# Merging the router's logits and the turn-back of the normalised rows into one matmul over an identity-plus-gate operand, and rescheduling the row scatter

A Trainium2 kernel in Tile, reviewed for correctness before it was run.

## The reference

~~~python
import numpy as np
import jax
import jax.numpy as jnp
def _softmax(x, axis=-1):
    return jax.nn.softmax(x, axis=axis)
def _gelu(x):
    return jax.nn.gelu(x, approximate=True)
def _silu(x):
    return jax.nn.silu(x)
def _sigmoid(x):
    return jax.nn.sigmoid(x)
def _layernorm(x, axis=-1, eps=1e-05):
    m = jnp.mean(x, axis=axis, keepdims=True)
    v = jnp.var(x, axis=axis, keepdims=True)
    return (x - m) / jnp.sqrt(v + eps)
def _scatter_add(tgt, idx, src, axis=0):
    return tgt.at[idx].add(src)
def _segment_sum(src, seg, n):
    return jax.ops.segment_sum(src, seg, n)
kernel_name = 'mk_adaln_d1_jaxref_r8_e8062f'
def setup_inputs(seed: int=0):
    np.random.seed(seed)
    _w = jnp.asarray
    def _L0_attn_setup():
        import jax, jax.numpy as jnp
        import numpy as np
        H = 16
        W = 32
        D_MODEL = 128
        D_FF = 512
        EPS = 1e-05
        def _layernorm(x, g, b):
            mu = jnp.mean(x, axis=-1, keepdims=True)
            var = jnp.mean(jnp.square(x - mu), axis=-1, keepdims=True)
            return (x - mu) * jax.lax.rsqrt(var + EPS) * g + b
        def _sliding_attn(q, k, v, w):
            B, Hh, S, d = q.shape
            nc = S // w
            qc = q.reshape(B, Hh, nc, w, d)
            kp = jnp.pad(k, ((0, 0), (0, 0), (w, w), (0, 0)))
            vp = jnp.pad(v, ((0, 0), (0, 0), (w, w), (0, 0)))
            idx = (jnp.arange(nc) * w)[:, None] + jnp.arange(3 * w)[None, :]
            kc = kp[:, :, idx, :]
            vc = vp[:, :, idx, :]
            scores = jnp.einsum('bhcqd,bhckd->bhcqk', qc, kc)
            q_pos = jnp.arange(nc)[:, None, None] * w + jnp.arange(w)[None, :, None]
            k_pos = jnp.arange(nc)[:, None, None] * w - w + jnp.arange(3 * w)[None, None, :]
            rel = k_pos - q_pos
            valid = (jnp.abs(rel) <= w) & (k_pos >= 0) & (k_pos < S)
            scores = jnp.where(valid[None, None], scores, jnp.float32(-1000000000.0))
            p = jax.nn.softmax(scores, axis=-1)
            out = jnp.einsum('bhcqk,bhckd->bhcqd', p, vc)
            return out.reshape(B, Hh, S, d)
        key = jax.random.key(seed)
        ks = jax.random.split(key, 8)
        B, S = (2, 512)
        src = jax.random.normal(ks[0], (B, S, D_MODEL), dtype=jnp.float32)
        ln1_g = jnp.ones((D_MODEL,), jnp.float32)
        ln1_b = jnp.zeros((D_MODEL,), jnp.float32)
        ln2_g = jnp.ones((D_MODEL,), jnp.float32)
        ln2_b = jnp.zeros((D_MODEL,), jnp.float32)
        W1 = jax.random.normal(ks[1], (D_MODEL, D_FF), jnp.float32) * 0.02
        b1 = jnp.zeros((D_FF,), jnp.float32)
        W2 = jax.random.normal(ks[2], (D_FF, D_MODEL), jnp.float32) * 0.02
        b2 = jnp.zeros((D_MODEL,), jnp.float32)
        return {'src': src, 'ln1_g': ln1_g, 'ln1_b': ln1_b, 'ln2_g': ln2_g, 'ln2_b': ln2_b, 'W1': W1, 'b1': b1, 'W2': W2, 'b2': b2}
    _L0_attn_in = _L0_attn_setup()
    def _L0_ffn_setup():
        import jax, jax.numpy as jnp
        import numpy as np
        TOP_K = 2
        def _ffn(x, w1, b1, w2, b2):
            h = jax.nn.gelu(x @ w1.T + b1, approximate=False)
            return h @ w2.T + b2
        key = jax.random.key(seed)
        ks = jax.random.split(key, 10)
        D, F, E = (128, 512, 8)
        s = 0.02
        return {'x': jax.random.normal(ks[0], (2, 512, D), dtype=jnp.float32), 'gate_w': jax.random.normal(ks[1], (E, D), dtype=jnp.float32) * s, 'w1': jax.random.normal(ks[2], (E, F, D), dtype=jnp.float32) * s, 'b1': jax.random.normal(ks[3], (E, F), dtype=jnp.float32) * s, 'w2': jax.random.normal(ks[4], (E, D, F), dtype=jnp.float32) * s, 'b2': jax.random.normal(ks[5], (E, D), dtype=jnp.float32) * s, 'sw1': jax.random.normal(ks[6], (F, D), dtype=jnp.float32) * s, 'sb1': jax.random.normal(ks[7], (F,), dtype=jnp.float32) * s, 'sw2': jax.random.normal(ks[8], (D, F), dtype=jnp.float32) * s, 'sb2': jax.random.normal(ks[9], (D,), dtype=jnp.float32) * s}
    _L0_ffn_in = _L0_ffn_setup()
    _L0_c = _w((lambda *s: np.random.randn(*s).astype(np.float32) * 0.05)(4, 128))
    _L0_wmod = _w((lambda *s: np.random.randn(*s).astype(np.float32) * 0.05)(128, 6 * 128) * 128 ** (-0.5))
    _d = {'L0_attn_src': _L0_attn_in['src'], 'L0_attn_ln1_g': _L0_attn_in['ln1_g'], 'L0_attn_ln1_b': _L0_attn_in['ln1_b'], 'L0_attn_ln2_g': _L0_attn_in['ln2_g'], 'L0_attn_ln2_b': _L0_attn_in['ln2_b'], 'L0_attn_W1': _L0_attn_in['W1'], 'L0_attn_b1': _L0_attn_in['b1'], 'L0_attn_W2': _L0_attn_in['W2'], 'L0_attn_b2': _L0_attn_in['b2'], 'L0_ffn_gate_w': _L0_ffn_in['gate_w'], 'L0_ffn_w1': _L0_ffn_in['w1'], 'L0_ffn_b1': _L0_ffn_in['b1'], 'L0_ffn_w2': _L0_ffn_in['w2'], 'L0_ffn_b2': _L0_ffn_in['b2'], 'L0_ffn_sw1': _L0_ffn_in['sw1'], 'L0_ffn_sb1': _L0_ffn_in['sb1'], 'L0_ffn_sw2': _L0_ffn_in['sw2'], 'L0_ffn_sb2': _L0_ffn_in['sb2'], 'L0_c': _L0_c, 'L0_wmod': _L0_wmod}
    _x0 = _d['L0_attn_src']
    _d['L0_attn_src'] = jax.random.normal(jax.random.fold_in(jax.random.key(seed), 1), (4, 1024, 128), dtype=_x0.dtype)
    del _x0
    return _d
def reference(L0_attn_src, L0_attn_ln1_g, L0_attn_ln1_b, L0_attn_ln2_g, L0_attn_ln2_b, L0_attn_W1, L0_attn_b1, L0_attn_W2, L0_attn_b2, L0_ffn_gate_w, L0_ffn_w1, L0_ffn_b1, L0_ffn_w2, L0_ffn_b2, L0_ffn_sw1, L0_ffn_sb1, L0_ffn_sw2, L0_ffn_sb2, L0_c, L0_wmod):
    def _L0_attn_ref(src, ln1_g, ln1_b, ln2_g, ln2_b, W1, b1, W2, b2):
        import jax, jax.numpy as jnp
        import numpy as np
        H = 16
        W = 32
        D_MODEL = 128
        D_FF = 512
        EPS = 1e-05
        def _layernorm(x, g, b):
            mu = jnp.mean(x, axis=-1, keepdims=True)
            var = jnp.mean(jnp.square(x - mu), axis=-1, keepdims=True)
            return (x - mu) * jax.lax.rsqrt(var + EPS) * g + b
        def _sliding_attn(q, k, v, w):
            B, Hh, S, d = q.shape
            nc = S // w
            qc = q.reshape(B, Hh, nc, w, d)
            kp = jnp.pad(k, ((0, 0), (0, 0), (w, w), (0, 0)))
            vp = jnp.pad(v, ((0, 0), (0, 0), (w, w), (0, 0)))
            idx = (jnp.arange(nc) * w)[:, None] + jnp.arange(3 * w)[None, :]
            kc = kp[:, :, idx, :]
            vc = vp[:, :, idx, :]
            scores = jnp.einsum('bhcqd,bhckd->bhcqk', qc, kc)
            q_pos = jnp.arange(nc)[:, None, None] * w + jnp.arange(w)[None, :, None]
            k_pos = jnp.arange(nc)[:, None, None] * w - w + jnp.arange(3 * w)[None, None, :]
            rel = k_pos - q_pos
            valid = (jnp.abs(rel) <= w) & (k_pos >= 0) & (k_pos < S)
            scores = jnp.where(valid[None, None], scores, jnp.float32(-1000000000.0))
            p = jax.nn.softmax(scores, axis=-1)
            out = jnp.einsum('bhcqk,bhckd->bhcqd', p, vc)
            return out.reshape(B, Hh, S, d)
        B, S, _ = src.shape
        d_head = D_MODEL // H
        qkv = src.reshape(B, S, H, d_head).transpose(0, 2, 1, 3)
        attn = _sliding_attn(qkv, qkv, qkv, W)
        attn = attn.transpose(0, 2, 1, 3).reshape(B, S, D_MODEL)
        x = _layernorm(src + attn, ln1_g, ln1_b)
        ff = jnp.maximum(x @ W1 + b1, 0.0) @ W2 + b2
        return _layernorm(x + ff, ln2_g, ln2_b)
    def _L0_ffn_ref(x, gate_w, w1, b1, w2, b2, sw1, sb1, sw2, sb2):
        import jax, jax.numpy as jnp
        import numpy as np
        TOP_K = 2
        def _ffn(x, w1, b1, w2, b2):
            h = jax.nn.gelu(x @ w1.T + b1, approximate=False)
            return h @ w2.T + b2
        B, S, D = x.shape
        E = gate_w.shape[0]
        xt = x.reshape(-1, D)
        scores = jax.nn.softmax(xt @ gate_w.T, axis=-1)
        topk_w, topk_idx = jax.lax.top_k(scores, TOP_K)
        out = jnp.zeros_like(xt)
        for e in range(E):
            we = jnp.sum(jnp.where(topk_idx == e, topk_w, 0.0), axis=-1)
            out = out + we[:, None] * _ffn(xt, w1[e], b1[e], w2[e], b2[e])
        out = out + _ffn(xt, sw1, sb1, sw2, sb2)
        return out.reshape(B, S, D)
    x = L0_attn_src
    mod = (_silu(L0_c) @ L0_wmod).reshape(L0_c.shape[0], 6, 1, -1)
    sa, ca, ga, sb, cb, gb = (mod[:, 0], mod[:, 1], mod[:, 2], mod[:, 3], mod[:, 4], mod[:, 5])
    ga = (2 * (ga >= 0) - 1) * jnp.maximum(jnp.abs(ga), 0.25)
    gb = (2 * (gb >= 0) - 1) * jnp.maximum(jnp.abs(gb), 0.25)
    h = _layernorm(x, axis=-1) * (1 + ca) + sa
    x = x + ga * _L0_attn_ref(h, L0_attn_ln1_g, L0_attn_ln1_b, L0_attn_ln2_g, L0_attn_ln2_b, L0_attn_W1, L0_attn_b1, L0_attn_W2, L0_attn_b2)
    h = _layernorm(x, axis=-1) * (1 + cb) + sb
    x = x + gb * _L0_ffn_ref(h, L0_ffn_gate_w, L0_ffn_w1, L0_ffn_b1, L0_ffn_w2, L0_ffn_b2, L0_ffn_sw1, L0_ffn_sb1, L0_ffn_sw2, L0_ffn_sb2)
    return x
_drawn_inputs = setup_inputs
def setup_inputs(seed=0):
    import zlib
    import numpy as np
    out = dict(_drawn_inputs(seed))
    spreads = {'L0_attn_ln1_g': (1.0, 0.2),
     'L0_attn_ln1_b': (0.0, 0.322),
     'L0_attn_ln2_g': (1.0, 0.2),
     'L0_attn_ln2_b': (0.0, 0.288),
     'L0_attn_b1': (0.0, 0.8),
     'L0_attn_b2': (0.0, 0.3)}
    factors = {'L0_attn_W1': 3.68,
     'L0_attn_W2': 2.909,
     'L0_ffn_gate_w': 8.0,
     'L0_ffn_w1': 8.0,
     'L0_ffn_b1': 8.0,
     'L0_ffn_w2': 8.0,
     'L0_ffn_b2': 22.552,
     'L0_ffn_sw1': 4.408,
     'L0_ffn_sb1': 8.0,
     'L0_ffn_sw2': 4.303,
     'L0_ffn_sb2': 8.0}
    for name, (base, spread) in spreads.items():
        noise = np.random.default_rng([zlib.crc32(name.encode()), seed]).standard_normal(out[name].shape)
        drawn = base * np.exp(spread * noise) if base else spread * noise
        out[name] = jnp.asarray(drawn.astype(out[name].dtype))
    for name, factor in factors.items():
        out[name] = (out[name] * factor).astype(out[name].dtype)
    return out
~~~

## The kernel before

This version passed the check below.

Parts that the change does not touch are left out, as marked.

~~~python
from contextlib import ExitStack
import concourse.bass as bass
import concourse.tile as tile
from concourse import mybir
from concourse._compat import with_exitstack
from concourse.masks import make_identity
F32 = mybir.dt.float32
BF16 = mybir.dt.bfloat16
I32 = mybir.dt.int32
AF = mybir.ActivationFunctionType
ALU = mybir.AluOpType
AX = mybir.AxisListType
P = 128
D = 128
B, S = 4, 1024
H, DH = 16, 8
W = 32
QT_N = 64
F = 512
NF = F // P
E = 8
BT = 4
GR = 256
SOON = 5
NSOON = (2 * 512 * SOON - E * (GR - 1)) // GR
REST = 2 * 4096 - NSOON * GR
NBIG = (REST // P - E) // 2
NSMALL = REST // P + E - 1 - 2 * NBIG
NLATE = NBIG + NSMALL
NG = NSOON + NLATE
LIST = 4096 + GR
ROWS = E * LIST + E * GR
WROW = F + NF * D + NF
TPB = S // P
NT = B * TPB
NBLK = NT // BT
LATE = NBLK - 3
EPS = 1e-5
MASKED = -1e9
# ... lines 40 to 58 left out
):
    nc = tc.nc
    cp = ctx.enter_context(tc.tile_pool(name="const", bufs=1))
    def const(name, shape, dtype=F32):
        return cp.tile(shape, dtype, tag=name, name=name)
    one = ctx.enter_context(tc.tile_pool(name="one", bufs=1))
    two = ctx.enter_context(tc.tile_pool(name="two", bufs=2))
    small = ctx.enter_context(tc.tile_pool(name="small", bufs=3))
# ... lines 67 to 69 left out
    def load_x(b, half):
        t0 = b * TPB + half * BT
        nc.sync.dma_start(xr[:, t0 : t0 + BT, :], x_v[b][:, half * BT : (half + 1) * BT, :])
    load_x(0, 0)
    ct = two.tile([P, B], F32, tag="yg", name="ct", bufs=3)
    nc.sync.dma_start(ct, c_t)
    wm = two.tile([P, 6 * D], F32, tag="ex", name="wm", bufs=3)
# ... lines 77 to 83 left out
    psb = ctx.enter_context(tc.tile_pool(name="psb", bufs=3, space=bass.MemoryType.PSUM))
    pss = ctx.enter_context(tc.tile_pool(name="pss", bufs=1, space=bass.MemoryType.PSUM))
    shared_bank = ctx.enter_context(tc.tile_pool(name="psq", bufs=1, space=bass.MemoryType.PSUM)).tile(
# ... lines 87 to 93 left out
    )
    def bank(name, shape=None):
        return pss.tile(shape or [P, 512], F32, tag="bank", name=name)
    def bcast(v, n=BT):
        return v.unsqueeze(1).to_broadcast([P, n, D])
    ones_p = const("ones_p", [P, P], BF16)
    tri_p = const("tri_p", [P, P], BF16)
    nc.vector.memset(ones_p, 1.0)
    def warm(n):
        for k in range(n):
            nc.tensor.matmul(
                shared_bank, lhsT=ones_p, rhs=ones_p.unsqueeze(1).to_broadcast([P, BT, P]),
                start=True, stop=True,
            )
    warm(14)
    ident = const("ident", [P, P])
    make_identity(nc, ident)
    sc = const("sc", [P, B])
    nc.scalar.activation(sc, ct, AF.Silu)
    scb = one.tile([P, BT * P], F32, tag="x1t", name="scb").rearrange("p (b q) -> p b q", q=P)
    nc.vector.tensor_copy(scb, sc.unsqueeze(2).to_broadcast([P, B, P]))
    nhalf = const("nhalf", [P, BT])
    nc.gpsimd.memset(nhalf, -0.5)
    identb = const("identb", [P, P], BF16)
    nc.vector.tensor_copy(identb, ident)
    blk = const("blk", [P, 4])
    nc.vector.tensor_reduce(
        blk, ident.rearrange("p (g j d) -> p j g d", j=4, d=DH), AX.XY, ALU.max
    )
    SUB, PARTS, SPAN = 16, 3, 3 * W
    RQ = SUB + PARTS
# ... lines 125 to 142 left out
    DV = DH + 1
# ... lines 144 to 149 left out
    hot = two.tile([P, SUB], F32, tag="yg", name="hot", bufs=3)
    nc.vector.tensor_reduce(hot, ident.rearrange("p (b r) -> p r b", r=SUB), AX.X, ALU.max)
    h2t = const("h2t", [P, NT * P])
    SETS = 8
    lists = tc.dram_tile([ROWS, D + 2], F32, name="lists")
# ... lines 155 to 157 left out
    blanks = [
        two.tile([P, SETS, D + 2], F32, tag="wg", name=f"blank{k}", bufs=4) for k in range(3)
# ... lines 160 to 164 left out
    def make_lists():
# ... lines 166 to 170 left out
        nc.gpsimd.iota(
            list_of, pattern=[[LIST, E]], base=0, channel_multiplier=0,
            allow_small_or_imprecise_dtypes=True,
        )
        nc.gpsimd.iota(
            place_of, pattern=[[2 * BT * P, NBLK], [1, BT]], base=0, channel_multiplier=2 * BT,
            allow_small_or_imprecise_dtypes=True,
        )
    def clear_lists(e):
# ... lines 180 to 184 left out
        r0 = min(e, E) * LIST + max(e - E, 0) * SETS * P
        end = r0 + (LIST if e < E else SETS * P)
        while r0 < end:
            n = min(SETS, (end - r0) // P)
# ... lines 189 to 195 left out
    g1 = const("g1", [P, D])
    nc.sync.dma_start(g1, ln1_g.partition_broadcast(P))
    b1f = const("b1f", [P, D])
    nc.sync.dma_start(b1f, ln1_b.partition_broadcast(P))
    fb2 = two.tile([P, D], F32, tag="xt", name="fb2")
    nc.sync.dma_start(fb2, ffb2.partition_broadcast(P))
    gb2 = two.tile([P, 2, D], F32, tag="yg", name="gb2", bufs=3)
    nc.sync.dma_start(gb2[:, 0, :], ln2_g.partition_broadcast(P))
    nc.sync.dma_start(gb2[:, 1, :], ln2_b.partition_broadcast(P))
    f1 = const("f1", [P, F])
    nc.sync.dma_start(f1, ffw1)
    f2 = const("f2", [P, NF, D])
    nc.sync.dma_start(f2, ffw2.rearrange("(c p) d -> p c d", p=P))
    fb1 = const("fb1", [P, NF])
    nc.sync.dma_start(fb1, ffb1)
    gate = const("gate", [P, E])
    nc.sync.dma_start(gate, gate_t)
    for b in range(1, B):
        load_x(b, 0)
        load_x(b, 1)
    b2e = const("b2e", [E + 1, D])
    nc.sync.dma_start(b2e, b2)
    ws = const("ws", [P, WROW])
    nc.sync.dma_start(ws, wcat[E * P : (E + 1) * P, :])
    to_groups(far)
    stats = {}
    BY_SCALAR = "b"
    def measure(src, tag):
        st = small.tile([P, BT, 6], F32, tag="st", name=f"st_{tag}")
        mv = small.tile([P, BT, 2], F32, tag="mv", name=f"mv_{tag}")
        rs = small.tile([P, BT], F32, tag="rs", name=f"rs_{tag}")
# ... lines 227 to 233 left out
        if tag[0] in BY_SCALAR:
            nm = small.tile([P, BT], F32, tag="nmean", name=f"nm_{tag}")
# ... lines 236 to 250 left out
    def wide_bank(name):
        return psb.tile([P, 2, 512], F32, tag="big", name=name)[:, 0, :]
    def turned(dst, src, scale, shift, name, space=bank):
        pt = space(name)
        for t in range(BT):
            nc.tensor.transpose(pt[:, t * P : (t + 1) * P], src[:, t, :], ident)
        nc.scalar.activation(dst, pt, AF.Identity, bias=shift, scale=scale)
    modt = const("modt", [P, 4, B])
    mod = const("mod", [P, B, 3, D])
    early = one.tile([P, NF * BT * P], F32, tag="hf", name="early")
    early = early.rearrange("p (s b a d) -> p s b a d", s=2, b=B, d=D)
    raw, signs = early[:, 0, :, :, :], early[:, 1, :, :, :]
    def modulation_columns():
        pm = bank("pmt")
        for k, a in enumerate((0, 1, 3, 4)):
            nc.tensor.matmul(
                pm[:, k * B : (k + 1) * B], lhsT=wm[:, a * D : (a + 1) * D], rhs=sc,
                start=True, stop=True,
            )
        pm = pm[:, 0 : 4 * B].rearrange("p (k b) -> p k b", b=B)
# ... lines 271 to 273 left out
    def modulation_rows():
        pm = psb.tile([P, B, 2, D], F32, tag="big", name="pmr")
        for b in range(B):
            for k, a in enumerate((2, 5)):
                nc.tensor.matmul(
                    pm[:, b, k, :], lhsT=scb[:, b, :], rhs=wm[:, a * D : (a + 1) * D],
                    start=True, stop=True, skip_group_check=True,
                )
        return pm
# ... lines 283 to 299 left out
    def half_of(b, half):
        t0 = b * TPB + half * BT
        return xr[:, t0 : t0 + BT, :]
    def measure_x(b, half):
        measure(half_of(b, half), f"a{b}_{half}")
    def apply_x(b, half):
        if (b, half) == (0, 1):
            n4 = two.tile([P, BT, D], F32, tag="y", name="n4_0_1")
        else:
            n4 = one.tile([P, BT, D], F32, tag="n4", name=f"n4_{b}_{half}")
        apply(n4, half_of(b, half), f"a{b}_{half}")
        normed[b, half] = n4
    def keys(b, half):
        if half == 0:
            heads[b] = (
                two.tile([P, S], F32, tag="kt", name=f"kt{b}"),
                two.tile([P, 4, S], F32, tag="ks", name=f"ks{b}"),
                two.tile([P, 2 * TPB - 2, H // 2, 3, DV], F32, tag="win", name=f"win{b}"),
            )
        kt, ks, _ = heads[b]
        cols = slice(half * BT * P, (half + 1) * BT * P)
        turned(
            kt[:, cols], normed.pop((b, half)), modt[:, 1, b : b + 1], modt[:, 0, b : b + 1],
            f"pk{b}_{half}",
        )
    def spread_keys(b, half, j):
        kt, ks, _ = heads[b]
        cols = slice(half * BT * P, (half + 1) * BT * P)
        if j < 2:
            nc.vector.tensor_scalar(ks[:, j, cols], kt[:, cols], blk[:, j : j + 1], None, ALU.mult)
        else:
            nc.scalar.activation(ks[:, j, cols], kt[:, cols], AF.Copy, scale=blk[:, j : j + 1])
    def make_v(b, half):
        v9 = v9s[b % 2]
        kt = heads[b][0]
        pt = bank(f"pv{b}_{half}")
        for t in range(BT):
            cols = slice((half * BT + t) * P, (half * BT + t + 1) * P)
            nc.tensor.transpose(pt[:, t * P : (t + 1) * P], kt[:, cols], ident)
        pt = pt.rearrange("p (t h s d) -> p t h s d", h=H // 2, s=2, d=DH)
        for s in range(2):
            nc.scalar.copy(
                v9[:, half * BT : (half + 1) * BT, :, 2 * s, 0:DH], pt[:, :, :, s, :]
            )
        if half:
# ... lines 345 to 356 left out
    def scores(i):
        b, t = divmod(i, TPB)
        kt, ks, _ = heads[b]
        ps = [psb.tile([P, 2, 512], F32, tag="big", name=f"s_{i}_{gp}") for gp in range(2)]
        heads_of = lambda g: ps[g // 2][:, g % 2, 0 : 4 * SPAN].rearrange("p (j k) -> p j k", k=SPAN)
        tiles = []
        for c in range(4):
            q0 = t * P + c * W
            k0 = min(max(q0 - W, 0), S - SPAN)
            for g in range(4):
                rows = slice(W * g, W * (g + 1))
                tiles.append((heads_of(g)[W * c : W * (c + 1), :, :], rows, q0, k0))
        for to, rows, q0, k0 in tiles:
            u = (q0 - k0) // W
            mark = nc.tensor.matmul(
                to, lhsT=identb[rows, rows],
                rhs=near[rows, u, :].unsqueeze(1).to_broadcast([W, 4, SPAN]),
                start=True, stop=False, skip_group_check=True,
            )
        small_done["s", i] = mark
        for to, rows, q0, k0 in tiles:
            nc.tensor.matmul(
                to, lhsT=kt[rows, q0 : q0 + W], rhs=ks[rows, :, k0 : k0 + SPAN],
                start=False, stop=True, skip_group_check=True,
            )
        scored[i] = ps
        spare[i] = ps[0][:, :, 4 * SPAN : 512]
    def peaks(i):
        nm = small.tile([P, H], F32, tag="nm", name=f"nm{i}")
        ps = scored.pop(i)
        for gp in range(2):
            nc.vector.tensor_reduce(
                nm[:, 8 * gp : 8 * gp + 8].rearrange("p (g j) -> p g j", g=2),
                ps[gp][:, :, 0 : 4 * SPAN].rearrange("p g (j k) -> p g j k", k=SPAN),
                AX.X, ALU.max, negate=True,
            )
        maxes[i] = nm
    small_done, scored, maxes, spare = {}, {}, {}, {}
    def parts_of(i):
        nm = maxes.pop(i)
        parts = npads[i % 2].rearrange("p j (g r) -> p r g j", r=32)[:, SUB:RQ, :, :]
        rest = small.tile([P, H], F32, tag="rest", name=f"rest{i}")
# ... lines 399 to 405 left out
    def maxima(i):
        if i + 1 < NT:
            pq = spare.pop(i + 1)
        else:
            pq = psb.tile([P, 2, 512], F32, tag="big", name="pq")[:, :, 4 * SPAN : 512]
        pq = pq.bitcast(BF16)
        for j in range(4):
            half = slice(j % 2 * P, (j % 2 + 1) * P)
            nc.tensor.transpose(pq[:, j // 2, half], npads[i % 2][:, j, :], identb)
        nqs[i] = two.tile([P, 4, P], BF16, tag="nq", name=f"nq{i}")
        nc.scalar.copy(nqs[i].rearrange("p (a j) q -> p a (j q)", a=2), pq)
    def exponentials(i):
        b, t = divmod(i, TPB)
        kt, ks, _ = heads[b]
        nq = nqs.pop(i)
        ps = [psb.tile([P, 2, 4, 2, QT_N], F32, tag="big", name=f"st_{i}_{gp}") for gp in range(2)]
        both = offset(t, 0) == offset(t, 1)
        for qi in range(1 if both else 2):
            mine = slice(0, 2) if both else slice(qi, qi + 1)
            for k in range(QT_N // SUB):
                w, sub = 2 * offset(t, qi) + k, slice(SUB * k, SUB * (k + 1))
                for g in range(4):
                    rows = slice(32 * g, 32 * g + RQ)
                    mark = nc.tensor.matmul(
                        ps[g // 2][:, g % 2, :, mine, sub],
                        lhsT=far[rows, w, :],
                        rhs=nq.rearrange("p j (a q) -> p j a q", a=2)[rows, :, mine, sub],
                        start=k == 0 and qi == 0, stop=False, skip_group_check=True,
                    )
        small_done["e", i] = mark
        for qi in range(2):
            q0, k0 = t * P + qi * QT_N, window(t, qi)
            for g in range(4):
                rows = slice(32 * g, 32 * (g + 1))
                nc.tensor.matmul(
                    ps[g // 2][:, g % 2, :, qi, :],
                    lhsT=kt[rows, k0 : k0 + P], rhs=ks[rows, :, q0 : q0 + QT_N],
                    start=False, stop=True, skip_group_check=True,
                )
        exps[i] = ps
    def evaluate(i, gp):
        ex = two.tile([P, 2, 4, 2, QT_N], F32, tag="ex", name=f"ex_{i}_{gp}", bufs=3)
# ... lines 448 to 450 left out
    def values(i):
# ... lines 452 to 454 left out
        for r in range(2):
            for qi in range(2):
                w = 2 * t + qi
                edge = w == 0 or w == 2 * TPB - 1
                v = v9[:, t, :, :, :] if edge else win[:, w - 1, :, :, :]
                for s in (1, 0):
                    for c in range(4):
                        h = 8 * r + 2 * c + s
                        own = v[:, h // 2, s : 2 * s + 1, :].rearrange("p s d -> p (s d)")
                        gp, g2, j = h // 8, h // 4 % 2, h % 4
                        nc.tensor.matmul(
                            o[32 * c : 32 * c + DV * (s + 1), r, qi * QT_N : (qi + 1) * QT_N],
                            lhsT=own, rhs=exps[i, gp][:, g2, j, qi, :],
                            start=s == 1 and r == 0 and qi == 0, stop=s == 0, skip_group_check=True,
                        )
        pos[i] = one.tile([P, 2, P], F32, tag="ot", name=f"ot{i}")
        nc.scalar.copy(pos[i], o)
    def turn_values(i):
        b, t = divmod(i, TPB)
        o = shared_bank[:, 256:512]
        ot = pos.pop(i)
        for r in range(2):
            nc.tensor.transpose(o[:, r * P : (r + 1) * P], ot[:, r, :], ident)
        o = o.rearrange("p (c r) -> p c r", r=32)[:, :, 0 : 2 * DV]
        o = o.rearrange("p c (s d) -> p c s d", d=DV)
        if i % BT == 0:
            blocks[i // BT] = two.tile([P, BT, D], F32, tag="y", name=f"y{i // BT}")
        y = blocks[i // BT][:, i % BT, :].rearrange("p (h s d) -> p h s d", s=2, d=DH)
        rd = small.tile([P, H // 2, 2], F32, tag="rd", name=f"rd{i}")
# ... lines 484 to 495 left out
    def apply_y(m):
        x1 = two.tile([P, BT, D], F32, tag="x1", name=f"x1_{m}")
        apply(x1, blocks.pop(m), f"b{m}")
        kept[m] = (x1,)
    def turn(m, space=bank):
        (x1,) = kept[m]
        x1t = one.tile([P, BT * P], F32, tag="x1t", name=f"x1t_{m}")
        turned(x1t, x1, g1t, b1t, f"px1_{m}", space)
        nc.gpsimd.tensor_tensor(x1, x1, bcast(g1), ALU.mult)
        nc.gpsimd.tensor_tensor(x1, x1, bcast(b1f), ALU.add)
        nc.gpsimd.tensor_tensor(x_of(m), x_of(m), bcast(mod_of(m, 1)), ALU.add)
        hf = one.tile([P, NF, BT * P], F32, tag="hf", name=f"hf_{m}")
        kept[m] = x1, x1t, hf
    def widen(m, c):
        x1, x1t, hf = kept[m]
        pf = bank(f"pf{m}_{c}")
        nc.tensor.matmul(pf, lhsT=f1[:, c * P : (c + 1) * P], rhs=x1t, start=True, stop=True)
        nc.scalar.activation(hf[:, c, :], pf, AF.Relu, bias=fb1[:, c : c + 1])
    def widen_pair(m, c0):
        _, x1t, hf = kept[m]
        pf = psb.tile([P, 2, BT * P], F32, tag="big", name=f"pf{m}_{c0}")
        for c in range(2):
            w = f1[:, (c0 + c) * P : (c0 + c + 1) * P]
            nc.tensor.matmul(pf[:, c, :], lhsT=w, rhs=x1t, start=True, stop=True)
        for c in range(2):
            bias = fb1[:, c0 + c : c0 + c + 1]
            nc.scalar.activation(hf[:, c0 + c, :], pf[:, c, :], AF.Relu, bias=bias)
    def narrow(m, space=bank):
        x1, _, hf = kept[m]
        pg = space(f"pg{m}").rearrange("p (t d) -> p t d", d=D)
        for t in range(BT):
            for c in range(NF):
                nc.tensor.matmul(
                    pg[:, t, :], lhsT=hf[:, c, t * P : (t + 1) * P], rhs=f2[:, c, :],
                    start=c == 0, stop=c == NF - 1,
# ... lines 531 to 541 left out
    def add_x(m):
        nc.vector.tensor_tensor(x_of(m), x_of(m), kept[m][0], ALU.add)
        measure(x_of(m), f"d{m}")
    def apply_x2(m):
        apply(kept[m][0], x_of(m), f"d{m}")
    def turn_again(m, space=bank):
        x1, _ = kept.pop(m)
        b = m * BT // TPB
        turned(
            h2t[:, m * BT * P : (m + 1) * BT * P], x1, modt[:, 3, b : b + 1], modt[:, 2, b : b + 1],
            f"ph{m}", space,
        )
    routing = {}
    def corner(name):
        return shared_bank
    def score_experts(m, space=bank):
        lg = space(f"pl{m}")[:, 0 : BT * E].rearrange("p (t e) -> p t e", e=E)
        for t in range(BT):
            cols = slice((m * BT + t) * P, (m * BT + t + 1) * P)
            nc.tensor.matmul(lg[:, t, :], lhsT=h2t[:, cols], rhs=gate, start=True, stop=True)
        routing[m] = lg
    def start_route(m):
        lg = routing[m]
        mx = small.tile([P, BT], F32, tag="mx", name=f"mx{m}")
        nc.vector.tensor_reduce(mx, lg, AX.X, ALU.max, negate=True)
        pr = small.tile([P, BT, E], F32, tag="pr", name=f"pr{m}")
        nc.vector.tensor_tensor(pr, lg, mx.unsqueeze(2).to_broadcast([P, BT, E]), ALU.add)
        routing[m] = pr
    def route_exp(m):
        nc.scalar.activation(routing[m], routing[m], AF.Exp)
    def route(m):
        pr = routing[m]
        sm = small.tile([P, BT], F32, tag="sm", name=f"sm{m}")
        nc.vector.tensor_reduce(sm, pr, AX.X, ALU.add)
        nc.vector.reciprocal(sm, sm)
        nc.vector.tensor_tensor(pr, pr, sm.unsqueeze(2).to_broadcast([P, BT, E]), ALU.mult)
        four = [P, BT, E, E]
        other, own = pr.unsqueeze(2).to_broadcast(four), pr.unsqueeze(3).to_broadcast(four)
        gt = small.tile(four, BF16, tag="gt", name=f"gt{m}", bufs=1)
        eq = small.tile(four, BF16, tag="eq", name=f"eq{m}", bufs=1)
# ... lines 582 to 585 left out
        rk = small.tile([P, BT, E], F32, tag="rk", name=f"rk{m}")
        nc.vector.tensor_reduce(rk, gt, AX.X, ALU.add)
        nc.vector.scalar_tensor_tensor(
            we[:, m * BT : (m + 1) * BT, 0:E], rk, 2.0, pr, ALU.is_lt, ALU.mult
        )
        mine = small.tile([P, BT, E], BF16, tag="mine", name=f"mine{m}", bufs=2)
        nc.vector.tensor_scalar(mine, rk, 2.0, None, ALU.is_lt)
        upto = small.tile([P, BT + 1, E], BF16, tag="upto", name=f"upto{m}", bufs=2)
        if m == 0:
            nc.vector.memset(upto[:, 0, :], 0.0)
        else:
            nc.vector.tensor_copy(upto[:, 0, :], counted[m - 1][:, BT, :])
        for t in range(BT):
            nc.vector.tensor_tensor(upto[:, t + 1, :], upto[:, t, :], mine[:, t, :], ALU.add)
        counted[m] = upto
        routing[m] = rk, pr, mine
    counted, listed, mapped = {}, {}, []
    def turn_back(m, space=bank):
        pt = space(f"pb{m}")
        for t in range(BT):
            cols = slice((m * BT + t) * P, (m * BT + t + 1) * P)
            nc.tensor.transpose(pt[:, t * P : (t + 1) * P], h2t[:, cols], ident)
        pt = pt.rearrange("p (t d) -> p t d", d=D)
        rows2 = [
            two.tile([P, BT, D + 2], F32, tag=f"row{k}", name=f"row{m}_{k}") for k in range(2)
        ]
        for k in range(2):
            nc.scalar.copy(rows2[k][:, :, 0:D], pt)
        listed[m] = rows2
    def count(m, space=bank):
        _, _, mine = routing[m]
        both = space(f"pc{m}")
        pc = both[:, 0 : BT * E]
        flat = lambda v: v.rearrange("p t e -> p (t e)")
        nc.tensor.matmul(pc, lhsT=tri_p, rhs=flat(mine), start=True, stop=False)
        nc.tensor.matmul(pc, lhsT=ones_p, rhs=flat(counted[m][:, 0:BT, :]), start=False, stop=True)
        if m in (SOON - 1, NBLK - 1):
            pn = both[:, BT * E : (BT + 1) * E]
            nc.tensor.matmul(pn, lhsT=ones_p, rhs=counted[m][:, BT, :], start=True, stop=True)
            mapped.append(pn)
        routing[m] = (*routing[m], pc.rearrange("p (t e) -> p t e", e=E))
    def locate(m):
        rk, pr, _, pc = routing[m]
        at_row = small.tile([P, BT, E], F32, tag="at_row", name=f"at_row{m}")
        nc.vector.tensor_tensor(
            at_row, pc, list_of.unsqueeze(1).to_broadcast([P, BT, E]), ALU.add
        )
        routing[m] = rk, pr, at_row
    def address(m):
        rk, pr, at_row = routing.pop(m)
        rowf = small.tile([P, 2, BT], F32, tag="rowf", name=f"rowf{m}")
        rowi = small.tile([P, 2, BT], I32, tag="rowi", name=f"rowi{m}")
        for k in range(2):
            row = listed[m][k]
            for v, dst in ((at_row, rowf[:, k, :]), (pr, row[:, :, D])):
                own = small.tile([P, BT, E], F32, tag="own", name=f"own{m}_{k}")
                nc.vector.scalar_tensor_tensor(own, rk, float(k), v, ALU.is_equal, ALU.mult)
                nc.vector.tensor_reduce(dst, own, AX.X, ALU.add)
            nc.vector.tensor_scalar(
                whole(row)[:, :, D + 1], place_of[:, m * BT : (m + 1) * BT], float(k * BT), None,
                ALU.add,
            )
        nc.vector.tensor_copy(rowi, rowf)
        listed[m] = listed[m], rowi
    sent = []
    def alone(inst, group, why):
# ... lines 652 to 656 left out
    def send_one(m, t, k, i=None, part=None):
        rows2, rowi = listed[m]
        apart()
        go_out = nc.gpsimd.indirect_dma_start(
            out=lists, out_offset=bass.IndirectOffsetOnAxis(ap=rowi[:, k, t : t + 1], axis=0),
            in_=rows2[k][:, t, :], in_offset=None,
        )
        alone(go_out.ins, "lists", "every row of the lists is written by one token")
        sent.append(go_out.ins)
        mark = small_done.get((part, i if part == "s" else i and i - 2))
        if mark is not None:
            tc.add_manual_dep(
# ... lines 669 to 684 left out
    def start_map():
        big = two.tile([P, 2 * BT * P], F32, tag="ex", name="map", bufs=3)
# ... lines 687 to 692 left out
        ):
            nc.gpsimd.iota(
                v, pattern=[[by, v.shape[1]]], base=base, channel_multiplier=0,
                allow_small_or_imprecise_dtypes=True,
            )
        pn = mapped.pop()
# ... lines 699 to 721 left out
    def soon_map():
# ... lines 723 to 744 left out
        spread(
            big, own, whose, names[:, 0:E], [(slice(0, NSOON), origin)], ahead[:, 0:NSOON],
            begins_soon,
        )
# ... lines 749 to 755 left out
    def make_map():
# ... lines 757 to 784 left out
        done = big[:, 456 : 456 + NLATE * E].rearrange("p (g e) -> p g e", e=E)
        kinds = slice(0, NBIG), slice(NBIG, NLATE)
        for k, own in enumerate(kinds):
            size = [P, own.stop - own.start, E]
            nc.vector.tensor_tensor(
                done[:, own, :], last[:, k, :].unsqueeze(1).to_broadcast(size),
                number[:, own].unsqueeze(2).to_broadcast(size), ALU.is_le,
            )
        whose = big[:, 200 : 200 + NLATE]
        nc.vector.tensor_reduce(whose, done, AX.X, ALU.add)
        origin = big[:, 232 : 232 + 2 * (E + 1)].rearrange("p (k e) -> p k e", k=2)
        for k, size in enumerate((GR, P)):
            nc.vector.scalar_tensor_tensor(
                origin[:, k, 0:E], first[:, k, :], float(-size), base, ALU.mult, ALU.add
            )
        nc.vector.scalar_tensor_tensor(
# ... lines 801 to 810 left out
    def after(get, others):
        for inst in others:
            tc.add_manual_dep(
# ... lines 814 to 817 left out
    def fetch(g):
        k, n = order[g]
        table = begins_soon if g < NSOON else begins
        row = nc.sync.value_load(table[0:1, 0, k : k + 1], min_val=0, max_val=ROWS - n * P)
        whose = nc.sync.value_load(table[0:1, 1, k : k + 1], min_val=0, max_val=(E - 1) * P)
        def weights_of():
            wg = two.tile([P, WROW], F32, tag="wg", name=f"wg{g}", bufs=4)
# ... lines 825 to 828 left out
        xg = two.tile([P, 2, D + 2], F32, tag="xg", name=f"xg{g}", bufs=6)[:, 0:n, :]
# ... lines 830 to 840 left out
    def turn_rows(g):
        xg, _ = fetched[g]
        n = order[g][1]
        pt = shared_bank[:, 0 : n * P]
        for j in range(n):
            nc.tensor.transpose(pt[:, j * P : (j + 1) * P], xg[:, j, 0:D], ident)
        xt = two.tile([P, GR], F32, tag="xt", name=f"xt{g}")[:, 0 : n * P]
        nc.scalar.copy(xt, pt)
        turned_rows[g] = xt
    def group_up(g):
# ... lines 851 to 853 left out
        hg = two.tile([P, NF, GR], F32, tag="win", name=f"hg{g}")[:, :, 0 : n * P]
        ph = psb.tile([P, NF, GR], F32, tag="big", name=f"ph{g}")[:, :, 0 : n * P]
        for c in range(NF):
            nc.tensor.matmul(
                ph[:, c, :], lhsT=wg[:, c * P : (c + 1) * P], rhs=xt, start=True, stop=True
            )
        for c in range(NF):
# ... lines 861 to 864 left out
    def group_down(g):
        xg, wg = fetched.pop(g)
        hg = hidden.pop(g)
        n = order[g][1]
        py = bank(f"pyg{g}", [P, GR // P, D])
        for j in range(n):
            for c in range(NF):
                nc.tensor.matmul(
                    py[:, j, :], lhsT=hg[:, c, j * P : (j + 1) * P],
                    rhs=wg[:, F + c * D : F + (c + 1) * D], start=c == 0, stop=c == NF - 1,
                )
        yg = two.tile([P, GR // P, D], F32, tag="yg", name=f"yg{g}", bufs=3)
        for j in range(n):
            nc.vector.tensor_scalar(yg[:, j, :], py[:, j, :], xg[:, j, D : D + 1], None, ALU.mult)
        places = small.tile([P, 2, BT], I32, tag="rowi", name=f"places{g}")
# ... lines 880 to 889 left out
    def read(m, parts=1):
        if m == 0:
            read_back[0] = two.tile([P, 4, 2, BT, D], F32, tag="ks", name="back0")
        if m < 4:
            back = read_back[0][:, m, :, :, :]
        else:
            back = two.tile([P, 2, BT, D], F32, tag="wg", name=f"back{m}", bufs=4)
        n = 2 * BT * P
        rows = results[m * n : (m + 1) * n, :].rearrange("(p k t) d -> p k t d", k=2, t=BT)
        for i in range(parts):
            own = slice(i * BT // parts, (i + 1) * BT // parts)
            get = nc.sync.dma_start(back[:, :, own, :], rows[:, :, own, :])
            if m == 0 and i == 0:
                for inst in arrived:
                    tc.add_manual_dep(
# ... lines 905 to 921 left out
    def combine(m, parts=1):
# ... lines 923 to 925 left out
        for i in range(parts):
            own = slice(i * n, (i + 1) * n)
            y0, y1, xs = y[:, 0, own, :], y[:, 1, own, :], x_of(m)[:, own, :]
            if m not in paired:
# ... lines 930 to 935 left out
    def combine_on_top(m, parts):
        y = read_back[m, "own"]
        py = weights.pop((m, "sum"))
        for k in range(2):
            nc.tensor.matmul(
                py.rearrange("p t d -> p (t d)"), lhsT=ident,
                rhs=y[:, k, :, :].rearrange("p t d -> p (t d)"),
                start=False, stop=k == 1, skip_group_check=True,
            )
        n = BT // parts
        for i in range(parts):
            own = slice(i * n, (i + 1) * n)
            y0, xs = y[:, 0, own, :], x_of(m)[:, own, :]
            nc.vector.tensor_tensor(y0, py[:, own, :], bcast(mod_of(m, 2), n), ALU.mult)
            nc.vector.tensor_tensor(xs, xs, y0, ALU.add)
            store(m, own)
    def up(m):
        if m < LATE:
            hg = two.tile([P, NF, BT * P], F32, tag="ks", name=f"hs{m}")
        elif m == NBLK - 1:
            hg = one.tile([P, NF, BT * P], F32, tag="hf", name=f"hs{m}")
        else:
            if m == LATE:
                hidden["late"] = two.tile([P, 2, NF, BT * P], F32, tag="ks", name="hs_late")
            hg = hidden["late"][:, m - LATE, :, :]
        for c0 in range(0, NF, 2):
            ph = psb.tile([P, 2, BT * P], F32, tag="big", name=f"phs{m}_{c0}")
            for c in range(c0, c0 + 2):
                nc.tensor.matmul(
                    ph[:, c - c0, :], lhsT=ws[:, c * P : (c + 1) * P],
                    rhs=h2t[:, m * BT * P : (m + 1) * BT * P], start=True, stop=True,
                )
            for c in range(c0, c0 + 2):
# ... lines 969 to 974 left out
    def weigh(m):
        pw = shared_bank[0 : E + 1, :]
        for t in range(BT):
            nc.tensor.transpose(pw[:, t * P : (t + 1) * P], we[:, m * BT + t, :], ident)
        if m % 2 == 0:
            weights[m // 2] = two.tile([E + 1, 2, BT * P], F32, tag="kt", name=f"wt{m}")
        nc.scalar.copy(weights[m // 2][:, m % 2, :], pw)
    def down(m, space=bank):
        hg = hidden.pop((m, "shared"))
        wt = weights[m // 2][:, m % 2, :]
        py = space(f"py{m}").rearrange("p (t d) -> p t d", d=D)
        for t in range(BT):
            nc.tensor.matmul(
                py[:, t, :], lhsT=wt[:, t * P : (t + 1) * P], rhs=b2e, start=t == 0, stop=False,
                skip_group_check=True,
            )
        for t in range(BT):
            for c in range(NF):
                nc.tensor.matmul(
                    py[:, t, :], lhsT=hg[:, c, t * P : (t + 1) * P],
                    rhs=ws[:, F + c * D : F + (c + 1) * D],
                    start=False, stop=c == NF - 1, skip_group_check=True,
                )
        weights[m, "sum"] = py
    def settle(m):
        py = weights.pop((m, "sum"))
        acc = two.tile([P, BT, D], F32, tag="y", name=f"acc{m}")
# ... lines 1002 to 1026 left out
    SENDS = ((0, 0), (0, 3), (1, 2), (2, 0))
    unsent = {}
    for m in range(NBLK):
        q = m * BT
        at(q + 7, "A", measure_y, m)
        at(q + 7, "B", apply_y, m)
        at(q + 8, "b", turn, m)
        at(q + 8, "d", widen, m, 0)
        at(q + 9, "a", widen, m, 1)
        at(q + (10 if m < 4 else 9), "w", widen, m, 2)
        at(q + 10, "b", widen, m, 3)
        at(q + 10, "d", narrow, m)
        at(q + 11, "A", add_ff, m)
        at(q + 11, "B", measure_ff, m)
        at(q + 12, "B", apply_ff, m)
        at(q + 13, "c", add_x, m)
        at(q + 14, "B", apply_x2, m)
        at(q + 15, "a", turn_again, m)
        at(q + 15, "d", score_experts, m)
        at(q + 16, "A", start_route, m)
        at(q + (17 if m < 4 else 16), "b", route_exp, m)
        at(q + 17, "B", route, m)
        at(q + 17, "c", turn_back, m)
        at(q + 18, "a", count, m)
        at(q + 18, "B", locate, m)
        at(q + 18, "B", address, m)
        if m == SOON - 1:
            at(q + 18, "B", start_map)
        i, left = q + (20 if m < 4 else 19), [(t, k) for t in range(BT) for k in range(2)]
        while left and i < NT + 3:
            for part, n in zip("se", SENDS[i % 4]):
                for t, k in left[:n]:
                    at(i, part, send_one, m, t, k, i, part)
                left = left[n:]
            i += 1
        unsent[m] = left
    for e in range(E + 2):
        at(4 + 6 * e // 5, "C", clear_lists, e)
        if e < 2:
            at(4 + 6 * e // 5, "C", make_blank, e + 1)
    measure_x(0, 0)
    modulation_columns()
    pmr = modulation_rows()
    apply_x(0, 0)
# ... lines 1071 to 1147 left out
    def group():
        g = work[1]
        if g < 0:
            turn_rows(0)
            turn_rows(1)
            group_up(0)
        else:
            if g + 2 < NG:
                turn_rows(g + 2)
# ... lines 1157 to 1160 left out
        fetch_some()
    add_ff(6)
    turn_again(5, wide_bank)
    weigh(0)
    measure_y(7)
    measure_ff(6)
    soon_map()
    apply_y(7)
    up(0)
    post()
    post()
    weigh(1)
    turn(7, wide_bank)
    up(1)
    apply_ff(6)
    score_experts(5, corner)
    start_route(5)
    route_exp(5)
    post()
    post()
    route(5)
    down(0)
    fetch_soon()
    post()
    add_x(6)
    widen_pair(7, 0)
    post()
    post()
    weigh(2)
    post()
    post()
    widen_pair(7, 2)
    settle(0)
    apply_x2(6)
    down(1, wide_bank)
    turn_back(5, wide_bank)
    count(5, corner)
    place(5)
    narrow(7, wide_bank)
    post()
    turn_again(6, wide_bank)
    group()
    add_ff(7)
    measure_ff(7)
    apply_ff(7)
    add_x(7)
    post()
    group()
    score_experts(6, corner)
    start_route(6)
    route_exp(6)
    settle(1)
    up(2)
    post()
    group()
    up(3)
    post()
    post()
    post()
    post()
    weigh(3)
    down(2, wide_bank)
    route(6)
    count(6, corner)
    turn_back(6, wide_bank)
    place(6)
    apply_x2(7)
    group()
    group()
    settle(2)
    weigh(4)
    post()
    turn_again(7, wide_bank)
    post()
    post()
    post()
    score_experts(7, corner)
    start_route(7)
    route_exp(7)
    route(7)
    down(3, wide_bank)
    post()
    post()
    post()
    count(7, corner)
    turn_back(7, wide_bank)
    place(7)
    group()
    post()
    group()
    post()
    make_map()
    post()
    up(4)
    fetch_late()
    group()
    group()
    settle(3)
    group()
    post()
    post()
    down(4, wide_bank)
    settle(4)
    while work[1] < NG:
        group()
    for m in range(NBLK):
        read(m, 2 if m == 0 else 1)
    up(5)
    weigh(5)
# ... lines 1270 to 1273 left out
    up(7)
    down(6, corner)
    combine(0, 2)
    combine(1)
    for m in range(2, 7):
        add_pair(m)
    down(7, wide_bank)
    for m in range(2, 7):
        combine(m)
    combine_on_top(7, 2)
def kernel(**inputs):
# ... lines 1285 to 1312 left out
    for name, v in given.items():
        v = np.ascontiguousarray(v)
        arrays[f"in_{name}"] = v
        args.append(
            nc.dram_tensor(f"in_{name}", v.shape, mybir.dt.from_np(v.dtype), kind="ExternalInput").ap()
        )
    args.append(nc.dram_tensor("out_0", (B, S, D), F32, kind="ExternalOutput").ap())
# ... lines 1320 to 1324 left out
~~~

## The change

The router logits and the token-major rows both come from the same stationary operand `h2t[:, cols]`. The change places the gate columns beside the identity in `ident_gate`, so that one matmul per 128 tokens yields 128 row values and 8 logits. One vector copy then evacuates both into the first row buffer, and a scalar copy (`second_rows`) makes the second choice's buffer. This saves tensor-engine passes and PSUM traffic, and lets the scatters of the early blocks start one step sooner.

~~~diff
--- before.py
+++ after.py
@@ -105,9 +105,10 @@
                 shared_bank, lhsT=ones_p, rhs=ones_p.unsqueeze(1).to_broadcast([P, BT, P]),
                 start=True, stop=True,
             )
     warm(14)
-    ident = const("ident", [P, P])
+    ident_gate = const("ident_gate", [P, D + E])
+    ident, gate = ident_gate[:, 0:D], ident_gate[:, D : D + E]
     make_identity(nc, ident)
     sc = const("sc", [P, B])
     nc.scalar.activation(sc, ct, AF.Silu)
     scb = one.tile([P, BT * P], F32, tag="x1t", name="scb").rearrange("p (b q) -> p b q", q=P)
@@ -207,9 +208,8 @@
     f2 = const("f2", [P, NF, D])
     nc.sync.dma_start(f2, ffw2.rearrange("(c p) d -> p c d", p=P))
     fb1 = const("fb1", [P, NF])
     nc.sync.dma_start(fb1, ffb1)
-    gate = const("gate", [P, E])
     nc.sync.dma_start(gate, gate_t)
     for b in range(1, B):
         load_x(b, 0)
         load_x(b, 1)
@@ -553,14 +553,29 @@
         )
     routing = {}
     def corner(name):
         return shared_bank
-    def score_experts(m, space=bank):
-        lg = space(f"pl{m}")[:, 0 : BT * E].rearrange("p (t e) -> p t e", e=E)
-        for t in range(BT):
-            cols = slice((m * BT + t) * P, (m * BT + t + 1) * P)
-            nc.tensor.matmul(lg[:, t, :], lhsT=h2t[:, cols], rhs=gate, start=True, stop=True)
-        routing[m] = lg
+    def take_rows(m, t0=0, n=2):
+        if t0 == 0:
+            listed[m] = [
+                two.tile([P, BT, D + size], F32, tag=f"row{k}", name=f"row{m}_{k}")
+                for k, size in enumerate((E, 2))
+            ]
+        if n == BT:
+            pt = psb.tile([P, 2, 512], F32, tag="big", name=f"pl{m}")
+        else:
+            pt = bank(f"pl{m}_{t0}", [P, 1, 512])
+        pt = pt[:, :, 0 : 2 * (D + E)].rearrange("p b (t c) -> p b t c", t=2)
+        for t in range(n):
+            cols = slice((m * BT + t0 + t) * P, (m * BT + t0 + t + 1) * P)
+            nc.tensor.matmul(
+                pt[:, t // 2, t % 2, :], lhsT=h2t[:, cols], rhs=ident_gate, start=True, stop=True
+            )
+        row = listed[m][0][:, t0 : t0 + n, :]
+        nc.vector.tensor_copy(row.rearrange("p (b t) c -> p b t c", t=2), pt)
+        routing[m] = listed[m][0][:, :, D : D + E]
+    def second_rows(m):
+        nc.scalar.copy(listed[m][1][:, :, 0:D], listed[m][0][:, :, 0:D])
     def start_route(m):
         lg = routing[m]
         mx = small.tile([P, BT], F32, tag="mx", name=f"mx{m}")
         nc.vector.tensor_reduce(mx, lg, AX.X, ALU.max, negate=True)
@@ -599,20 +614,8 @@
             nc.vector.tensor_tensor(upto[:, t + 1, :], upto[:, t, :], mine[:, t, :], ALU.add)
         counted[m] = upto
         routing[m] = rk, pr, mine
     counted, listed, mapped = {}, {}, []
-    def turn_back(m, space=bank):
-        pt = space(f"pb{m}")
-        for t in range(BT):
-            cols = slice((m * BT + t) * P, (m * BT + t + 1) * P)
-            nc.tensor.transpose(pt[:, t * P : (t + 1) * P], h2t[:, cols], ident)
-        pt = pt.rearrange("p (t d) -> p t d", d=D)
-        rows2 = [
-            two.tile([P, BT, D + 2], F32, tag=f"row{k}", name=f"row{m}_{k}") for k in range(2)
-        ]
-        for k in range(2):
-            nc.scalar.copy(rows2[k][:, :, 0:D], pt)
-        listed[m] = rows2
     def count(m, space=bank):
         _, _, mine = routing[m]
         both = space(f"pc{m}")
         pc = both[:, 0 : BT * E]
@@ -1041,19 +1044,18 @@
         at(q + 12, "B", apply_ff, m)
         at(q + 13, "c", add_x, m)
         at(q + 14, "B", apply_x2, m)
         at(q + 15, "a", turn_again, m)
-        at(q + 15, "d", score_experts, m)
+        at(q + 15, "d", take_rows, m, 0, BT)
         at(q + 16, "A", start_route, m)
         at(q + (17 if m < 4 else 16), "b", route_exp, m)
         at(q + 17, "B", route, m)
-        at(q + 17, "c", turn_back, m)
         at(q + 18, "a", count, m)
         at(q + 18, "B", locate, m)
         at(q + 18, "B", address, m)
         if m == SOON - 1:
             at(q + 18, "B", start_map)
-        i, left = q + (20 if m < 4 else 19), [(t, k) for t in range(BT) for k in range(2)]
+        i, left = q + 19, [(t, k) for t in range(BT) for k in range(2)]
         while left and i < NT + 3:
             for part, n in zip("se", SENDS[i % 4]):
                 for t, k in left[:n]:
                     at(i, part, send_one, m, t, k, i, part)
@@ -1172,9 +1174,9 @@
     weigh(1)
     turn(7, wide_bank)
     up(1)
     apply_ff(6)
-    score_experts(5, corner)
+    take_rows(5, 0, BT)
     start_route(5)
     route_exp(5)
     post()
     post()
@@ -1192,9 +1194,9 @@
     widen_pair(7, 2)
     settle(0)
     apply_x2(6)
     down(1, wide_bank)
-    turn_back(5, wide_bank)
+    second_rows(5)
     count(5, corner)
     place(5)
     narrow(7, wide_bank)
     post()
@@ -1205,9 +1207,9 @@
     apply_ff(7)
     add_x(7)
     post()
     group()
-    score_experts(6, corner)
+    take_rows(6, 0, BT)
     start_route(6)
     route_exp(6)
     settle(1)
     up(2)
@@ -1221,9 +1223,9 @@
     weigh(3)
     down(2, wide_bank)
     route(6)
     count(6, corner)
-    turn_back(6, wide_bank)
+    second_rows(6)
     place(6)
     apply_x2(7)
     group()
     group()
@@ -1233,18 +1235,18 @@
     turn_again(7, wide_bank)
     post()
     post()
     post()
-    score_experts(7, corner)
+    take_rows(7, 0, BT)
     start_route(7)
     route_exp(7)
     route(7)
     down(3, wide_bank)
     post()
     post()
     post()
     count(7, corner)
-    turn_back(7, wide_bank)
+    second_rows(7)
     place(7)
     group()
     post()
     group()
~~~

## The check

The check is the build for the chip, then a run in the instruction-level simulator with its race detector on. The run must end, and the outputs must be finite and agree with the reference within bounds. The ways it can end:

A. it passes
B. a data race: two accesses to the same memory (SBUF, PSUM or DRAM) that nothing orders, a PSUM bank conflict among them
C. a semaphore race: a wait that different increments can meet, or an increment or clear that is not ordered with a wait and can change what the wait sees
D. deadlock or hang: instructions wait on each other for ever, whether the build finds the cycle, the simulator stops, or the run times out
E. NaN or inf turns up in an output or on the way
F. wrong values: finite, but they differ from the reference by more than the check allows
G. a read of memory that was never written or still holds another tile's data, or an access out of bounds
H. the build refuses the kernel: no space, an operand or instruction that the hardware rules do not allow, or a check of the builder such as low-precision accumulation
I. the chip stops the program with an error

## The review, before the run

**Width of the scattered rows (least trusted).** `take_rows` allocates the row buffers with `D + size` for sizes `(E, 2)`. `listed[m][0]` is therefore [128, 4, 136] and `listed[m][1]` is [128, 4, 130]. `send_one` is not in the change and still passes `in_=rows2[k][:, t, :]` with `out=lists`, and `lists` is `[ROWS, D + 2]`, or 130 wide.

For k = 0 every indirect scatter therefore offers 136 elements for a 130-element row. A builder that compares the two sides refuses this.

If the builder takes the count from the SBUF side, each token spills 6 floats into the start of the next row of the list. The next row belongs to another token, often one sent by another DMA. The `alone(...)` note, "every row of the lists is written by one token", would then be false. A slice `0 : D + 2` is missing.

**Second row buffer.** The old `turn_back` filled both buffers: `for k in range(2): nc.scalar.copy(rows2[k][:, :, 0:D], pt)`. Now `take_rows` fills only buffer 0, and `second_rows` fills buffer 1.

The scheduling loop drops `at(q + 17, "c", turn_back, m)` and adds no `second_rows`. The only calls are `second_rows(5)`, `(6)` and `(7)`. Block 4 has q = 16, so its steps q+15 to q+18 are 31 to 34. For blocks 0 to 4 these steps therefore run wholly from the loop, and the blocks never get the copy.

For those blocks `address` writes only columns D and D+1 of buffer 1. `send_one(m, t, 1)` then reads 128 columns that nothing has written. Block 0 uses a fresh slot of tag `row1`, so those bytes are NaN. Unless the unwritten read or its NaN is stopped first, they would go to `lists`, then to `xg`, the expert matmuls and the output. Even if the build accepts the scatter, the run cannot pass.

**SBUF room.** Tag `row0` grows from 2080 to 2176 bytes per partition, with two slots, so 192 bytes more. Folding `gate` into `ident_gate` saves almost nothing. The visible tiles plus estimates for the hidden ones come close to the roughly 208 KiB per partition that the Trainium skill's SBUF page gives as usable. A refusal for lack of space is possible.

**PSUM layout.** Each bank of the `big` tile receives two 136-column results, 272 of 512 fp32 columns, and no matmul crosses a bank. Each matmul is a complete `start=True, stop=True` group. The second start in a bank clears bits but not data, so the first result survives. Safe.

**PSUM slots.** `psb` has three slots of two banks, and `pss` and `psq` take one bank each, eight in all. The extra `big` tile at step "d" is released by one vector copy that needs no later tensor-engine work. A stall is possible, but no cycle is visible.

**Shapes.** `pt` becomes [128, 2, 2, 136]. The row view `"p (b t) c -> p b t c"` with t=2 gives the same shape. The `n=2` branch is never called.

**Logits lifetime.** `routing[m]` points at columns D to D+E of buffer 0. `start_route` reads them into `pr` before `address` overwrites columns D and D+1, and tracked dependencies order the two. Safe.

**Identity slice.** `make_identity` and the transposes now use a view with a row step of 136. The inner step is still 1, and the gate DMA writes disjoint columns. `ident.rearrange` splits only the free dimension. Safe.

**Numerics.** An fp32 matmul against the identity replaces the transpose for the row values. The logits use the same operands as before. No concern.

**Earlier sends.** `i = q + 19` still follows `address` at q+18, and `rowi` is tracked. No concern.

**Which comes first.** The missing copy is certain to spoil the run, but the 136-against-130 scatter and the extra SBUF are met at build time. The main doubt is whether the builder compares the row widths. If it does not, the first symptom is the unwritten read or its NaN.

Chances: A 1%, B 8%, C 1%, D 2%, E 20%, F 4%, G 24%, H 39%, I 1%.

Forecast: H

## The result

The version failed with a data race.

~~~text
RaceCondition: Single-core race (core 0)
WRITE(lists_134) without proper synchronization with prior op WRITE(lists_134) that updates None to 16, but this WRITE only waited on None >= 0. Both are SDMA packets (numbered per (queue, engine) ring, over the whole run, in the order their producers registered them): prior is packet #3 on SWDGE queue 0 (qPoolDynamic) engine 0; current is packet #0 on SWDGE queue 0 (qPoolDynamic) engine 2: different SDMA engines of one queue, and nothing but a waited semaphore orders packets across engines. Remedy: wait the earlier DMA's semaphore before issuing the later one, or keep every packet of one dest [cut]
Prior Instruction I-3081 :  PL DMACopy wait:S[DMAHW0_49]>=160 out=[dt.float32@lists_134_set:[[130, 36864], [1, 130]]] in=[dt.float32@row0_0_2479_set:[[544, 128], [1, 136]], dt.int32@rowi0_2963_set:[[8, 128], [1, 1]], R[Pool_last_index_3079]] queue=qPoolDynamic mode=Copy oob_is_err=True cce_op=AluOpType.bypass single_packet=False ant_dge_precooked=False  update:S[DMASW0_49]+=16
Current Instruction I-3081 :  PL DMACopy wait:S[DMAHW0_49]>=160 out=[dt.float32@lists_134_set:[[130, 36864], [1, 130]]] in=[dt.float32@row0_0_2479_set:[[544, 128], [1, 136]], dt.int32@rowi0_2963_set:[[8, 128], [1, 1]], R[Pool_last_index_3079]] queue=qPoolDynamic mode=Copy oob_is_err=True cce_op=AluOpType.bypass single_packet=False ant_dge_precooked=False  update:S[DMASW0_49]+=16
Curr
~~~

## The repair

A later version passed the same check. Against the failing version:

~~~diff
--- before.py
+++ after.py
@@ -656,19 +656,19 @@
         tc.add_to_no_dep_group(group, inst)
     between = const("between", [P, 1])
     def apart():
         nc.gpsimd.memset(between, 0.0)
     def send_one(m, t, k, i=None, part=None):
         rows2, rowi = listed[m]
         apart()
         go_out = nc.gpsimd.indirect_dma_start(
             out=lists, out_offset=bass.IndirectOffsetOnAxis(ap=rowi[:, k, t : t + 1], axis=0),
-            in_=rows2[k][:, t, :], in_offset=None,
+            in_=rows2[k][:, t, 0 : D + 2], in_offset=None,
         )
         alone(go_out.ins, "lists", "every row of the lists is written by one token")
         sent.append(go_out.ins)
         mark = small_done.get((part, i if part == "s" else i and i - 2))
         if mark is not None:
             tc.add_manual_dep(
                 go_out.ins, mark.ins.name,
                 mybir.DependencyInfo(mybir.DependencyClass.Sync, mybir.DependencyReason.DATA),
                 reason="no scatter beside TensorE's small products",
@@ -1043,18 +1043,19 @@
         at(q + 11, "B", measure_ff, m)
         at(q + 12, "B", apply_ff, m)
         at(q + 13, "c", add_x, m)
         at(q + 14, "B", apply_x2, m)
         at(q + 15, "a", turn_again, m)
         at(q + 15, "d", take_rows, m, 0, BT)
         at(q + 16, "A", start_route, m)
         at(q + (17 if m < 4 else 16), "b", route_exp, m)
         at(q + 17, "B", route, m)
+        at(q + 17, "c", second_rows, m)
         at(q + 18, "a", count, m)
         at(q + 18, "B", locate, m)
         at(q + 18, "B", address, m)
         if m == SOON - 1:
             at(q + 18, "B", start_map)
         i, left = q + 19, [(t, k) for t in range(BT) for k in range(2)]
         while left and i < NT + 3:
             for part, n in zip("se", SENDS[i % 4]):
                 for t, k in left[:n]:
~~~

## Which parts matter

Each of these was run through the same check:

- only the part of the repair at lines 665 to 665 (from `in_=rows2[k][:, t, :], in_offset=None,`) of the failing version: read memory that it had not written, or went out of bounds ("RuntimeError: Attempt to read data for sbuf tensor row0_1_2480 (id: 215) accessed memory that's partially uninitialized")
- only the part of the repair at lines 1052 to 1052 (from `at(q + 18, "a", count, m)`) of the failing version: failed with a data race, as before

## Why

**The fault.** `take_rows` makes the first row buffer with `D + size` columns, where `size` is E = 8, so `listed[m][0]` has 136 columns. `send_one` was not changed and scatters the whole last axis: `in_=rows2[k][:, t, :], in_offset=None`. The destination is `tc.dram_tile([ROWS, D + 2], F32, name="lists")`, whose rows are 130 floats apart. The message prints both shapes: the source is `row0_0_2479_set:[[544, 128], [1, 136]]` (544 = 4 × 136) and the destination `lists_134_set:[[130, 36864], [1, 130]]`. The build did not refuse the difference.

With 136 floats sent per token, a token at list row r covers row r and the first 6 floats of row r + 1. List rows are handed out consecutively for each expert: `count` adds a product with `tri_p` to a product with `ones_p`. First and second choices share a list, and one scatter carries 128 first choices for 8 experts, so some of its tokens almost surely hold neighbouring rows. Their writes then overlap inside one DMA.

This fits the message, in which the prior and the current instruction are both I-3081, on SDMA engines 0 and 2 of one queue. No wait can go between two writes of one DMA. The `alone(...)` grouping rests on "every row of the lists is written by one token", and that no longer holds. The tool does not print the two overlapping addresses, so the 6-float overlap is arithmetic from the printed shapes.

**Why it came first.** For block 0, q = 0, so sending starts at i = 19. Since 19 % 4 = 3, `SENDS[3]` is `(2, 0)`, and the "s" part takes (t, k) = (0, 0) and then (0, 1). The name `row0_0` is block 0, k = 0. The current packet is #0 of its ring, which fits the first scatter of the run. The race is therefore met before any scatter reads the second buffer.

**A second fault lay behind it.** `turn_back` filled both buffers. `take_rows` fills only the first, and the schedule loop had no call of `second_rows`. With only the slice repaired, the check stopped at `row0_1_2480` as "partially uninitialized". That is block 0's second buffer, where `address` writes columns D and D + 1 and nothing writes columns 0 to 127.

**The repair.** `rows2[k][:, t, 0 : D + 2]` sends 130 floats, exactly one row, so two tokens with different rows no longer share a byte. That cures the race; it does not hide it. The run with only this part did not stop at the race and reached the second fault.

`at(q + 17, "c", second_rows, m)` has nothing to do with the race. With only that line the check failed with the race as before. It is needed for the unwritten buffer, and both parts together pass.

**Not settled.** No run shows whether the values in `lists` would have been wrong, or whether spills between different scatters would also have been reported.

## On a chip

Harm is likely: a spill that lands last replaces a neighbouring token's first six features with the sender's columns 130 to 135, which hold logits, and which write lands last is not fixed. This rests on the code and on the Trainium skill's DMA page, which says that no semaphore wait can separate two writes of one DMA and that overlapping rows of an HBM destination in one DMA keep some of the earlier row's data; it was not run on a chip. The unwritten second buffer would separately send stale SBUF bytes as features.

## The review in hindsight

The review named the cause and put it first: 136 floats offered for a 130-float row, the spill of 6, the false `alone` note and the missing slice. It also found the second fault. It chose another letter, H, with B at 8%.

Two steps went wrong. "A builder that compares the two sides refuses this" became the forecast, though no line or message shows such a comparison. Then "the first symptom is the unwritten read or its NaN" was said of the case where the build accepts the widths, without following the review's own spill to its end.

It said that the neighbouring row is "often one sent by another DMA". That holds, since first and second choices share a list, but it is not the whole of it: `count` numbers the tokens of one expert consecutively, so one scatter of 128 tokens over 8 experts almost surely holds neighbours too. The order of `left` and `SENDS[19 % 4]` puts the k = 0 scatter before the k = 1 scatter, so the overlapping write comes before the unwritten read. Both were readable before any run, and together they point to B if the build accepts the widths.

## What to carry to other kernels

When a buffer gains columns, look at every consumer that takes its whole last axis, above all an indirect DMA: here the build accepted 136 floats against a 130-float row. A scatter longer than the destination's row pitch overlaps whenever two of its indices are neighbours, and no wait can be placed inside one DMA. When one function that filled two buffers is split, check every call site for both halves, the schedule loop included. With two faults in hand, follow issue order to see which is met first.
